# A change to a kernel

A Trainium2 kernel in Tile. Each change is traced through the code before it is run; then its result is given, and at the end why.

## The inputs

From the reference program:

~~~python
kernel_name = 'mk_flamingo_gated_d1_seqx_r8_ae8b08'
~~~

The reference program's inputs, by name, type and shape:

~~~text
x: float32 [128, 64, 128]
ctx_1024: float32 [128, 64, 128]
mask_BxS2_ik0: int32 [128, 64]
g_xattn: float32 [1]
g_ffn: float32 [1]
L0_xattn_WQ: float32 [128, 128]
L0_xattn_WK: float32 [128, 128]
L0_xattn_WV: float32 [128, 128]
L0_xattn_WO: float32 [128, 128]
L0_ffn_gate_w: float32 [8, 128]
L0_ffn_gate_b: float32 [8]
L0_ffn_w1: float32 [8, 128, 128]
L0_ffn_b1: float32 [8, 128]
L0_ffn_w3: float32 [8, 128, 128]
L0_ffn_b3: float32 [8, 128]
L0_ffn_w2: float32 [8, 128, 128]
L0_ffn_b2: float32 [8, 128]
L0_ffn_ws1: float32 [256, 128]
L0_ffn_bs1: float32 [256]
L0_ffn_ws3: float32 [256, 128]
L0_ffn_bs3: float32 [256]
L0_ffn_ws2: float32 [128, 256]
L0_ffn_bs2: float32 [128]
~~~

## The kernel

This version passes the check below.

~~~python
import math
from contextlib import ExitStack
import numpy as np
import concourse.bass as bass
import concourse.tile as tile
from concourse import mybir
F32 = mybir.dt.float32
FR = mybir.dt.float32r
BF = mybir.dt.bfloat16
HP = mybir.dt.float16
I32 = mybir.dt.int32
AF = mybir.ActivationFunctionType
ALU = mybir.AluOpType
AX = mybir.AxisListType
PSUM = bass.MemoryType.PSUM
DRAM = bass.MemoryType.DRAM
NB, S, D = 128, 64, 128
T = NB * S
CB = 8
CT = CB * S
NCH = NB // CB
ST = 2 * CT
NPAIR = 28
ROW = 132
DUMP = 8 * 128
QSC = 16.0
BIG = 60000.0
def constants():
    p = np.arange(128)
    q32 = p % 32
    eye = np.eye(128, dtype=np.float32)
    f, h = {}, {}
    f["ident"] = eye
    f["rsel"] = q32[:, None] == q32[None, :]
    f["rexp"] = (p[:, None] // 32) == np.arange(4)[None, :]
    f["negi"] = -eye
    f["rev"] = (8 - np.arange(8))[None, :] * np.ones((128, 1))
    f["iota"] = p[:, None]
    pr = [(a, b) for a in range(8) for b in range(a + 1, 8)]
    f["elo"] = np.array([a for a, b in pr])[None, :] * np.ones((128, 1))
    f["ehi"] = np.array([b for a, b in pr])[None, :] * np.ones((128, 1))
    f["inv"] = np.full((128, 128), 1.0 / 128.0)
    r = np.arange(128)
    f["osel"] = ((r % 16)[:, None] == np.arange(16)[None, :]) & (r[:, None] < 48)
    f["pc3"] = np.stack([(r >= 1), (r >= 2)], 1)
    f["pc"] = np.stack([(r >= 16), (r >= 32)], 1)
    same = (p[:, None] // 32) == (p[None, :] // 32)
    tri = q32[:, None] > q32[None, :]
    h["fdiag"] = np.where(same & tri, -BIG, 0.0)
    h["irep"] = np.where(q32[:, None] == (np.arange(512)[None, :] % 32), BIG, 0.0)
    kk = np.arange(CT)[None, :] % 64
    k32 = np.arange(32)
    h2 = {}
    h2["frep"] = np.tile(np.where(k32[:, None] > k32[None, :], -BIG, 0.0), (1, CT // 32))
    h2["krep"] = np.where(kk - 32 == k32[:, None], BIG, 0.0)
    h["lstr"] = p[:, None] < p[None, :]
    h["ones"] = np.ones((128, 128))
    off, packs = {}, {}
    for nm, d, dt in (("cf", f, np.float32), ("ch", h, np.float16), ("cm", h2, np.float16)):
        o = 0
        for k, v in d.items():
            off[k] = (nm, o, v.shape[1])
            o += v.shape[1]
        packs[nm] = np.ascontiguousarray(np.concatenate([v.astype(dt) for v in d.values()], 1))
    i = np.zeros((128, 64 + 8), np.int32)
    i[:, :64] = np.arange(64)[None, :] * 128 + p[:, None]
    i[:, 64:] = T + np.arange(8)[None, :] * 128 + p[:, None]
    packs["ci"] = i
    return packs, off
PACKS, OFF = constants()
CENT = np.eye(128, dtype=np.float32) - np.float32(1.0 / 128.0)
OPT = {}
class K:
    def __init__(s, ctx, tc, A, nch):
        s.ctx, s.tc, s.nc, s.A, s.nch = ctx, tc, tc.nc, A, nch
        e = ctx.enter_context
        s.cp = e(tc.tile_pool(name="cp", bufs=1))
        s.dr = e(tc.tile_pool(name="dr", bufs=2, space=DRAM))
        s.steps = {}
        s.st = {c: {} for c in range(nch)}
        s.sx = {e: {} for e in range(nch // 2)}
        s.mvs, s.kins = {}, {}
    def at(s, n, f):
        s.steps.setdefault(n, []).append(f)
    def const(s, n):
        if n == "cent":
            return s.w3[:, 2]
        nm, o, w = OFF[n]
        return s.packs[nm][:, o:o + w]
    def masks(s, i):
        fr, kr = OFF["frep"], OFF["krep"]
        q = s.nc.scalar.dma_start if i == 0 else (lambda a, b: s.sync(a, b, 0))
        q(s.Kx[i][96:128].rearrange("p a b t -> p (a b) t"),
                    s.A["cm"][:, kr[1]:kr[1] + kr[2]].unsqueeze(1).to_broadcast([32, 16, CT]))
        q(s.Qs[i][96:128], s.A["cm"][:, fr[1]:fr[1] + fr[2]].unsqueeze(1).to_broadcast([32, 4, CT]))
    def setup(s):
        nc, A, cp, tp = s.nc, s.A, s.cp, s.tp
        s.Qs, s.Kx, s.Vx, s.oh = [], [], [], []
        for i in range(2):
            s.Qs.append(s.kp.tile([128, 4, CT], HP, tag=f"Qs{i}", name=f"Qs{i}"))
            s.Kx.append(s.kp.tile([128, 4, 4, CT], HP, tag=f"Kx{i}", name=f"Kx{i}"))
            s.Vx.append(s.kp.tile([128, 2 * CB, 4, 36], F32, tag=f"Vx{i}", name=f"Vx{i}"))
            s.oh.append(s.kp.tile([48, 16, 32], BF, tag=f"oh{i}", name=f"oh{i}"))
        s.packs = {}
        s.w3 = cp.tile([128, 3, 128], F32, name="w3s")
        s.packs["cf"] = cp.tile([128, PACKS["cf"].shape[1]], F32, name="cf")
        s.packs["ch"] = cp.tile([128, PACKS["ch"].shape[1]], HP, name="ch")
        s.wts = cp.tile([128, 3, 128], F32, name="wts3")
        s.wv, s.wo, s.wop = s.wts[:, 0], s.wts[:, 1], s.wts[:, 2]
        mi = tp.tile([128, 256], I32, name="mi")
        g2 = tp.tile([128, 2], F32, name="g2")
        m3 = tp.tile([48, 8, 32], I32, name="m3")
        s.load_c(0, 1)
        nc.scalar.dma_start(s.w3, A["wqk"].rearrange("w p d -> p w d"))
        s.load_c(0, 2)
        s.load_x(0)
        s.masks(0)
        nc.sync.dma_start(s.wts, A["wvo"].rearrange("w p d -> p w d"))
        nc.sync.dma_start(s.packs["cf"], A["cf"])
        nc.sync.dma_start(s.packs["ch"], A["ch"])
        nc.sync.dma_start(mi, A["maskT"])
        nc.sync.dma_start(g2, A["g2"])
        nc.sync.dma_start(m3, A["mask3"])
        kv = s.Kx[0].rearrange("p a b t -> p (a b t)").bitcast(F32)
        nc.vector.memset(kv[0:96, 0:2560], 0.0)
        nc.gpsimd.memset(kv[0:96, 2560:4096], 0.0)
        s.vinit(0)
        s.wqc = cp.tile([128, 128], F32, name="wqc")
        s.proj(0, "k")
        s.qkout(0, "k")
        wps = s.po.tile([128, 512], F32, tag="po", name="wps")
        nc.tensor.matmul(wps[:, :128], s.w3[:, 2], s.w3[:, 0], start=True, stop=True)
        nc.vector.tensor_copy(s.wqc, wps[:, :128])
        s.proj(0, "q")
        s.qkout(0, "q")
        s.kin(0)
        s.qin(0)
        s.vproj(0)
        s.vout(0)
        s.vin(0)
        for R in range(4):
            s.stats1(0, R)
        s.rstd(-2)
        s.scale(0)
        s.negb = cp.tile([128, 128], FR, name="negb")
        nc.vector.tensor_copy(s.negb, s.const("negi"))
        s.nm = cp.tile([128, 256], F32, name="nm")
        nc.vector.tensor_scalar(s.nm, mi, 0.0, 1.0 / (math.sqrt(8.0) * QSC * QSC), ALU.is_equal, ALU.mult)
        s.scale2(0)
        s.tg = cp.tile([128, 2], F32, name="tg")
        nc.scalar.activation(s.tg, g2, AF.Tanh)
        s.ones3 = cp.tile([3, 128], BF, name="ones3")
        nc.vector.memset(s.ones3, 1.0)
        s.mf = cp.tile([48, 8, 32], F32, name="mf")
        nc.vector.tensor_scalar(s.mf, m3, 0.0, None, ALU.not_equal)
        s.meanfix(0)
    def vinit(s, i):
        s.nc.gpsimd.memset(s.Vx[i], 0.0)
        for g in range(4):
            s.nc.gpsimd.memset(s.Vx[i][g * 32:g * 32 + 32, :, g, 32:36], 1.0)
    def setup2(s):
        nc = s.nc
        s.masks(1)
        kv = s.Kx[1].rearrange("p a b t -> p (a b t)").bitcast(F32)
        with s.tc.issue_after(s.rx0):
            nc.gpsimd.memset(kv[0:96], 0.0)
            s.vinit(1)
    def load_c(s, c, part=3):
        st = s.st[c]
        for i, (n, a) in enumerate((("cT", "ctxT"), ("xT", "xT"))):
            if part >> i & 1:
                st[n] = s.io.tile([128, CT], F32, tag=n, name=f"{n}{c}")
                s.sync(st[n], s.A[a][:, c * CT:(c + 1) * CT], c - 3)
    def sync(s, dst, src, after=None):
        k = max([a for a in s.kins if after is not None and a <= max(after, 0)], default=None)
        with (ExitStack() if k is None else s.tc.issue_after(s.kins[k])):
            return s.nc.sync.dma_start(dst, src)
    def load_x(s, e):
        st = s.sx[e]
        st["x"] = s.io.tile([128, 8, 128], F32, tag="x", name=f"x{e}", bufs=3)
        s.sync(st["x"], s.A["x"][e * ST:(e + 1) * ST, :].rearrange("(t p) d -> p t d", p=128), 2 * e - 4)
    def proj(s, c, o):
        nc, st = s.nc, s.st[c]
        n, w = ("xT", s.wqc) if o == "q" else ("cT", s.w3[:, 1])
        oh = st[o + "h"] = s.wk.tile([128, CT], HP, tag=o + "h", name=f"{o}h{c}")
        ol = st[o + "l"] = s.wk.tile([128, CT], HP, tag=o + "l", name=f"{o}l{c}")
        p = s.pp.tile([128, 512], F32, tag="pm", name=f"p{o}{c}")
        nc.tensor.matmul(p, w, st[n], start=True, stop=True)
        f = s.wk.tile([128, 512], F32, tag="pf", name=f"f{o}{c}")
        nc.scalar.activation(f, p, AF.Copy, scale=QSC)
        nc.scalar.activation(oh, p, AF.Copy, scale=QSC)
        (nc.gpsimd if c else nc.vector).tensor_tensor(ol, f, oh, ALU.subtract)
    def vproj(s, c):
        nc, st = s.nc, s.st[c]
        st["v"] = s.wk.tile([128, 4, 128], F32, tag="v", name=f"v{c}")
        p = s.pp.tile([128, 4, 128], F32, tag="pm", name=f"pv{c}")
        for j in range(4):
            nc.tensor.matmul(p[:, j], st["cT"][:, j * 128:(j + 1) * 128], s.wv, start=True, stop=True, skip_group_check=True)
        nc.scalar.copy(st["v"], p)
    def qkout(s, c, o):
        st = s.st[c]
        d = st[o + "d"] = s.dr.tile([4, 3, 32, CT], HP, tag=o + "d", name=f"{o}d{c}")
        for part, n in enumerate("hhl" if o == "q" else "hlh"):
            s.nc.sync.dma_start(d[:, part], st[o + n])
    def vout(s, c):
        st = s.st[c]
        st["vd"] = s.dr.tile([4, 128, 128], F32, tag="vd", name=f"vd{c}")
        s.nc.sync.dma_start(st["vd"].rearrange("t p c -> p t c"), st["v"])
    def kin(s, c):
        kx = s.Kx[c % 2]
        for h in range(4):
            k = s.nc.sync.dma_start(kx[h * 24:h * 24 + 24, :, h, :], s.st[c]["kd"][h].rearrange("a (d g) t -> (a d) g t", g=4))
        s.kins[c] = k.ins
    def qin(s, c):
        s.nc.sync.dma_start(s.Qs[c % 2][0:96], s.st[c]["qd"].rearrange("h a (d g) t -> (h a d) g t", g=4))
    def vin(s, c):
        for g in range(4):
            s.nc.sync.dma_start(s.Vx[c % 2][g * 32:(g + 1) * 32, :, g, 0:32],
                                s.st[c]["vd"].rearrange("t (x k) (g c) -> k (t x) g c", k=32, g=4)[:, :, g, :])
    def mv(s, i):
        if i not in s.mvs:
            s.mvs[i] = s.sm.tile([128, 2, 8, 2], F32, tag="mv", name=f"mv{i}", bufs=3)
        return s.mvs[i]
    def stats1(s, e, R):
        if OPT.get("st1act", 0) and e:
            nc, st = s.nc, s.sx[e]
            if R == 0:
                st["m1"] = s.sm.tile([128, 2, 8], F32, tag="m1", name=f"m1{e}")
            m, sl = st["m1"], slice(R * 2, R * 2 + 2)
            jk = s.sm.tile([128, 128], F32, tag="jk", name=f"jk{e}{R}", bufs=1)
            for t in range(R * 2, R * 2 + 2):
                nc.scalar.activation(jk, st["x"][:, t], AF.Copy, accum_out=m[:, 0, t:t + 1])
            nc.gpsimd.tensor_scalar(m[:, 0, sl], m[:, 0, sl], -1.0 / 128, None, ALU.mult)
            for t in range(R * 2, R * 2 + 2):
                nc.scalar.activation(jk, st["x"][:, t], AF.Square, bias=m[:, 0, t:t + 1], accum_out=m[:, 1, t:t + 1])
            nc.gpsimd.tensor_scalar(s.mv(e - 2)[:, 0, sl, 1], m[:, 1, sl], 1.0 / 128, None, ALU.mult)
            return
        s.stats(s.sx[e]["x"], s.mv(e - 2)[:, 0], R, f"a{e}")
    def stats2(s, e, R):
        s.stats(s.sx[e]["x1"], s.mv(e)[:, 1], R, f"b{e}")
    def stats(s, src, mv, R, nm):
        for j in range(R * 2, R * 2 + 2):
            bn = s.sm.tile([128, 6], F32, tag="bn" + nm[0], name=f"bn{nm}{j}")
            s.nc.vector.bn_stats(bn, src[:, j, :])
            s.nc.vector.bn_aggr(mv[:, j, :], bn)
    def rstd(s, i):
        V = s.nc.vector
        sl = slice(0 if i + 2 < s.nch // 2 else 1, 2 if i >= 0 else 1)
        n = sl.stop - sl.start
        v = s.mv(i)[:, sl, :, 1]
        tl = lambda t, dt=F32: s.sm.tile([128, 2, 8], dt, tag="rs" + t, name=f"rs{t}{i}")[:, sl]
        h, gi, y, a = tl("h"), tl("g", I32), tl("y"), tl("a")
        V.tensor_scalar(h, v, 1e-5, 0.5, ALU.add, ALU.mult)
        V.tensor_scalar(gi, h.bitcast(I32), 1, None, ALU.arith_shift_right)
        V.tensor_scalar(y.bitcast(I32), gi, -1.0, float(0x5F3759DF - 0x400000 - 2**31), ALU.mult, ALU.add)
        for _ in range(3):
            V.tensor_tensor(a, y, y, ALU.mult)
            V.tensor_tensor(a, a, h, ALU.mult)
            V.scalar_tensor_tensor(y, a, 1.5, y, ALU.subtract, ALU.mult)
        if sl.start == 0:
            s.sx[i + 2]["r1"] = y[:, 0]
        if sl.stop == 2:
            s.sx[i]["r2"] = y[:, n - 1]
    def scale(s, e):
        nc, st = s.nc, s.sx[e]
        st["rx"] = s.sm.tile([128, 8, 4], F32, tag="rx", name=f"rx{e}")
        i = nc.gpsimd.tensor_tensor(st["rx"], st["r1"].unsqueeze(2).to_broadcast([128, 8, 4]),
                                s.const("rexp").unsqueeze(1).to_broadcast([128, 8, 4]), ALU.mult)
        if e == 0:
            s.rx0 = i.ins
    def scale2(s, e):
        nc, st = s.nc, s.sx[e]
        p = s.pp.tile([128, 512], F32, tag="pm", name=f"psc{e}")
        nc.tensor.matmul(p[:, :32], s.const("rsel"), st["rx"].rearrange("p a b -> p (a b)"), start=True, stop=True)
        st["sc"] = s.sm.tile([128, 32], F32, tag="sc", name=f"sc{e}")
        nc.vector.tensor_tensor(st["sc"], p[:, :32], s.nm[:, e * 32:(e + 1) * 32], ALU.mult)
    def meanfix(s, c):
        nc, st, sx = s.nc, s.st[c], s.sx[c // 2]
        cs = s.sm.tile([128, 16], F32, tag="cs", name=f"cs{c}")
        (nc.gpsimd if OPT.get("mfp", 0) else nc.vector).tensor_reduce(cs, st["cT"].rearrange("p (a k) -> p a k", k=32), AX.X, ALU.add)
        if c % 2 == 0:
            sx["cd"] = s.sm.tile([128, 16], F32, tag="cd", name=f"cd{c}")
        cv = cs.rearrange("p (b h) -> p b h", h=2)
        nc.gpsimd.tensor_tensor(sx["cd"][:, (c % 2) * 8:(c % 2) * 8 + 8], cv[:, :, 1], cv[:, :, 0], ALU.subtract)
    def meanfix2(s, e):
        nc, st = s.nc, s.sx[e]
        p = s.pp.tile([128, 512], F32, tag="pm", name=f"pmf{e}")
        nc.tensor.matmul(p[:, :16], s.wv, st["cd"], start=True, stop=True)
        st["vm"] = s.sm.tile([128, 3, 16], F32, tag="vm", name=f"vm{e}")
        nc.scalar.activation(st["vm"], p[:, :16].unsqueeze(1).to_broadcast([128, 3, 16]), AF.Copy, scale=1.0 / 64.0)
    def meanfix3(s, e):
        nc, st = s.nc, s.sx[e]
        p2 = s.pp.tile([128, 512], F32, tag="pm", name=f"pmg{e}")
        nc.tensor.matmul(p2[:48, :128], st["vm"].rearrange("p a b -> p (a b)"), s.wo, start=True, stop=True)
        tl = lambda t, dt: s.sm.tile([48, 128], dt, tag=t, name=f"{t}{e}", bufs=1)
        w, h1, t1, h2 = tl("w", F32), tl("h1", BF), tl("t1", F32), tl("h2", BF)
        nc.scalar.copy(w, p2[:48, :128])
        pc = s.const("pc")
        nc.gpsimd.tensor_copy(h1, w)
        nc.gpsimd.tensor_scalar(t1, h1, pc[:48, 0:1], None, ALU.mult)
        nc.gpsimd.tensor_tensor(t1, t1, w, ALU.subtract)
        nc.gpsimd.tensor_copy(h2, t1)
        st["w3"] = s.sm.tile([48, 128], BF, tag="w3", name=f"w3{e}")
        nc.gpsimd.tensor_scalar(w, h2, pc[:48, 1:2], None, ALU.mult)
        nc.gpsimd.tensor_tensor(st["w3"], w, t1, ALU.subtract)
    def onehot(s, e):
        s.nc.gpsimd.tensor_tensor(s.oh[e % 2],
                                  s.const("osel")[:48].unsqueeze(2).to_broadcast([48, 16, 32]),
                                  s.mf[:, e, :].unsqueeze(1).to_broadcast([48, 16, 32]), ALU.mult)
    def unit(s, n):
        return n // 6, (n // 3) % 2, n % 3
    def S_(s, n):
        nc = s.nc
        c, Q, u = s.unit(n)
        st = s.st[c]
        qs, kx = s.Qs[c % 2], s.Kx[c % 2]
        p = s.ps.tile([128, 512], F32, tag="S", name=f"S{n}")
        if u == 0:
            for b in range(4):
                t = (Q * 4 + b) * 64
                for g in range(4):
                    nc.tensor.matmul(p[g * 32:g * 32 + 32, b * 128:b * 128 + 128], qs[0:96, g, t:t + 32],
                                     kx[0:96, g, :, t:t + 32], start=(b == 0), stop=False, skip_group_check=True,
                                     tile_position=(0, g * 32))
            nc.tensor.matmul(p, s.const("fdiag"), s.const("irep"), start=False, stop=False, skip_group_check=True)
        else:
            for bb in range(2):
                t = (Q * 4 + (u - 1) * 2 + bb) * 64
                for g in range(4):
                    nc.tensor.matmul(p[g * 32:g * 32 + 32, bb * 256:bb * 256 + 256], qs[:, g, t + 32:t + 64],
                                     kx[:, g, :, t:t + 64], start=(bb == 0), stop=False, skip_group_check=True,
                                     tile_position=(0, g * 32))
        h = 16 if u == 0 else 8
        mx = s.sm.tile([128, 16], FR, tag="mx", name=f"mx{n}", bufs=4)
        nc.vector.tensor_reduce(mx[:, :h], p.rearrange("p (h k) -> p h k", h=h), AX.X, ALU.max)
        st["S", Q, u] = p, mx
    def X_(s, n):
        nc = s.nc
        c, Q, u = s.unit(n)
        st = s.st[c]
        p, mx = st["S", Q, u]
        h = 16 if u == 0 else 8
        nc.tensor.matmul(p, s.negb, mx[:, :h].unsqueeze(2).to_broadcast([128, h, 512 // h]), start=False, stop=True, skip_group_check=True)
        if u < 2:
            for n in ("E", "T"):
                st[n, Q, u] = s.wk.tile([128, 4, 4, 32 + 32 * u], F32, tag=f"{n}{u}", name=f"{n}{u}{c}_{Q}")
        E = st["E", Q, min(u, 1)]
        for b in (range(4) if u == 0 else range(2 * u - 2, 2 * u)):
            k = (((c % 2) * 2 + Q) * 2 + (u > 0)) * 4 + b
            sc = s.sx[c // 2]["sc"][:, k:k + 1]
            src = p[:, b * 128:(b + 1) * 128] if u == 0 else p[:, (b % 2) * 256:(b % 2 + 1) * 256]
            nc.scalar.activation(E[:, b], src.rearrange("p (h k) -> p h k", h=4), AF.Exp, scale=sc)
    def T_(s, c, Q, u):
        st = s.st[c]
        f = lambda n: st[n, Q, min(u, 1)].rearrange("p a b c -> p (a b c)")[:, max(u - 1, 0) * 512:max(u - 1, 0) * 512 + 512]
        s.nc.vector.transpose(f("T"), f("E"))
    def AV(s, c, Q, hf):
        nc, st = s.nc, s.st[c]
        vx, ET = s.Vx[c % 2], st["T", Q, hf]
        if hf == 0:
            st["a", Q] = s.pa.tile([128, 2, 4, 36], F32, tag="A", name=f"A{c}_{Q}")
        a = st["a", Q]
        for h in range(4):
            for kb in range(hf + 1):
                for b in range(4):
                    v = vx[:, (Q * 4 + b) * 2 + kb].rearrange("p g c -> p (g c)")[:, h::4]
                    nc.tensor.matmul(a[b * 32:b * 32 + 32, hf, h], ET[:, b, h, kb * 32:kb * 32 + 32], v,
                                     start=(hf == 0 and h == 0), stop=(hf == 1 and kb == 1 and h == 3),
                                     skip_group_check=True, tile_position=(0, b * 32))
    def N_(s, e, R):
        nc, sx = s.nc, s.sx[e]
        a = s.st[e * 2 + R // 2]["a", R % 2].rearrange("p t h (g c) -> p (t h g) c", c=9)
        r = s.sm.tile([128, 32], F32, tag="rc", name=f"rc{e}_{R}")
        nc.vector.reciprocal(r, a[:, :, 8])
        sx["An", R] = s.wk.tile([128, 2, 128], F32, tag="An", name=f"An{e}_{R}")
        nc.vector.tensor_tensor(sx["An", R].rearrange("p t (w c) -> p (t w) c", c=8), a[:, :, 0:8],
                                r.unsqueeze(2).to_broadcast([128, 32, 8]), ALU.mult)
    def Y_(s, e, R):
        nc, sx = s.nc, s.sx[e]
        p = sx["po", R] = s.po.tile([128, 4, 128], F32, tag="po", name=f"po{e}_{R}")
        for j in range(2):
            nc.tensor.transpose(p[:, j], sx["An", R][:, j], s.const("ident"))
        sx["AT", R] = s.wk.tile([128, 2, 128], F32, tag="AT", name=f"AT{e}_{R}")
        nc.scalar.copy(sx["AT", R], p[:, 0:2])
    def W_(s, e, R):
        nc, st = s.nc, s.sx[e]
        p = st["po", R]
        for j in range(2):
            nc.tensor.matmul(p[:, 2 + j], st["AT", R][:, j], s.wop, start=(j == 0), stop=(j == 1), skip_group_check=True)
        nc.tensor.matmul(p[:, 2], s.oh[e % 2][:, R * 4:R * 4 + 4].rearrange("p b q -> p (b q)"), st["w3"], start=False, stop=True, skip_group_check=True)
        if R == 0:
            st["x1"] = s.wk.tile([128, 8, 128], F32, tag="x1", name=f"x1{e}", bufs=2)
        sl = slice(R * 2, R * 2 + 2)
        nc.vector.scalar_tensor_tensor(st["x1"][:, sl], p[:, 2:4], s.tg[:, 0:1], st["x"][:, sl], ALU.mult, ALU.add)
    def norm2(s, e):
        nc, st = s.nc, s.sx[e]
        r = st["r2"]
        nb = s.sm.tile([128, 8], F32, tag="nb", name=f"nb{e}")
        nc.vector.scalar_tensor_tensor(nb, s.mv(e)[:, 1, :, 0], -1.0, r, ALU.mult, ALU.mult)
        nc.vector.tensor_scalar(nb, nb, 1.0, None, ALU.add)
        st["rw"] = s.wk.tile([128, 8, ROW], F32, tag="rw", name=f"rw{e}", bufs=3)
        for t in range(8):
            nc.scalar.activation(st["rw"][:, t, 0:128], st["x1"][:, t], AF.Identity, bias=nb[:, t:t + 1], scale=r[:, t:t + 1])
    def xpose(s, e, hf):
        nc, st = s.nc, s.sx[e]
        if hf == 0:
            st["xf"] = s.wk.tile([128, ST], F32, tag="xf", name=f"xf{e}")
        p = s.po.tile([128, 4, 128], F32, tag="po", name=f"pt{e}{hf}")
        for j in range(4):
            nc.tensor.transpose(p[:, j], st["rw"][:, hf * 4 + j, 0:128], s.const("ident"))
        nc.scalar.copy(st["xf"][:, hf * 512:hf * 512 + 512], p.rearrange("p a b -> p (a b)"))
    def logits(s, G, e):
        nc, st = s.nc, s.sx[e]
        i = G.index(e)
        p = s.po.tile([128, 512], F32, tag="po", name=f"pg{e}")
        for t in range(8):
            nc.tensor.matmul(p[:, t * 8:t * 8 + 8], st["xf"][:, t * 128:(t + 1) * 128], s.gw, start=True, stop=True, skip_group_check=True)
        if i == 0:
            s.sx[G[0]]["l"] = s.sm.tile([128, 64 * len(G)], F32, tag="gl", name=f"gl{e}", bufs=2)
        nc.scalar.copy(s.sx[G[0]]["l"][:, i * 64:i * 64 + 64], p[:, :64])
    def gate(s, G):
        e = G[0]
        nc, st = s.nc, s.sx[e]
        V = nc.vector
        nt = 8 * len(G)
        tl = lambda n, w=8 * nt, dt=F32: s.sm.tile([128, w], dt, tag="g" + n, name=f"g{n}{e}", bufs=1)
        v8 = lambda t: t.rearrange("p (t e) -> p t e", e=8)
        b8 = lambda t: t.unsqueeze(2).to_broadcast([128, nt, 8])
        l = st["l"]
        eq, oh1, l2, oh2, dx = tl("eq"), tl("o1"), tl("l2"), tl("o2"), tl("dx", 9 * nt)
        m1, k1, m2, k2 = tl("m1", nt), tl("k1", nt), tl("m2", nt), tl("k2", nt)
        rev = s.const("rev").unsqueeze(1).to_broadcast([128, nt, 8])
        V.tensor_reduce(m1, v8(l), AX.X, ALU.max)
        V.tensor_tensor(v8(eq), v8(l), b8(m1), ALU.is_equal)
        V.tensor_tensor(v8(eq), v8(eq), rev, ALU.mult)
        V.tensor_reduce(k1, v8(eq), AX.X, ALU.max)
        V.tensor_tensor(v8(oh1), v8(eq), b8(k1), ALU.is_equal)
        V.scalar_tensor_tensor(l2, oh1, -1e30, l, ALU.mult, ALU.add)
        V.tensor_reduce(m2, v8(l2), AX.X, ALU.max)
        V.tensor_tensor(v8(eq), v8(l2), b8(m2), ALU.is_equal)
        V.tensor_tensor(v8(eq), v8(eq), rev, ALU.mult)
        V.tensor_reduce(k2, v8(eq), AX.X, ALU.max)
        V.tensor_tensor(v8(oh2), v8(eq), b8(k2), ALU.is_equal)
        V.tensor_tensor(oh1, oh1, oh2, ALU.add)
        V.tensor_tensor(v8(dx[:, :8 * nt]), v8(l), b8(m1), ALU.subtract)
        V.tensor_tensor(dx[:, 8 * nt:], m2, m1, ALU.subtract)
        nc.scalar.activation(dx, dx, AF.Exp)
        z, w2, sw = tl("z", nt), tl("w2", nt), tl("sw", nt)
        V.tensor_reduce(z, v8(dx[:, :8 * nt]), AX.X, ALU.add)
        V.reciprocal(z, z)
        V.tensor_scalar(z, z, s.tg[:, 1:2], None, ALU.mult)
        V.tensor_tensor(w2, z, dx[:, 8 * nt:], ALU.mult)
        V.tensor_tensor(sw, k1, k2, ALU.is_lt)
        V.tensor_tensor(m1, w2, z, ALU.subtract)
        V.tensor_tensor(sw, sw, m1, ALU.mult)
        for i, q in enumerate(G):
            rw, f = s.sx[q]["rw"], slice(i * 8, i * 8 + 8)
            V.tensor_tensor(rw[:, :, 128], z[:, f], sw[:, f], ALU.add)
            V.tensor_tensor(rw[:, :, 129], w2[:, f], sw[:, f], ALU.subtract)
            nc.gpsimd.tensor_copy(rw[:, :, 130].bitcast(I32), s.packs["ci"][:, q * 8:q * 8 + 8])
            nc.gpsimd.memset(rw[:, :, 131], 0.0)
        ph = s.sm.tile([128, nt, NPAIR], HP, tag="ph", name=f"ph{e}")
        m = v8(oh1)
        o = 0
        for a in range(7):
            n = 7 - a
            nc.gpsimd.tensor_tensor(ph[:, :, o:o + n], m[:, :, a + 1:8], m[:, :, a:a + 1].to_broadcast([128, nt, n]), ALU.mult)
            o += n
        st["ph"] = ph
    def route(s, G):
        e, nt = G[0], 8 * len(G)
        nc, st = s.nc, s.sx[e]
        V = nc.vector
        R = s.rt
        ph = st["ph"]
        p = s.po.tile([128, nt + 1, NPAIR], F32, tag="po", name=f"pp{e}")
        one = s.const("ones")
        nc.tensor.matmul(p[:, 1:], one, ph[:, 0:1].to_broadcast([128, nt, NPAIR]), start=True, stop=False, skip_group_check=True)
        for t in range(1, nt):
            nc.tensor.matmul(p[:, t + 1:], one, ph[:, t:t + 1].to_broadcast([128, nt - t, NPAIR]), start=False, stop=False, skip_group_check=True)
        nc.tensor.matmul(p[:, 0:nt], s.const("lstr"), ph, start=False, stop=True, skip_group_check=True)
        pr = s.sm.tile([128, nt + 1, NPAIR], F32, tag="rp", name=f"rp{e}", bufs=1)
        nc.scalar.copy(pr, p)
        p = pr
        tl = lambda n, w=NPAIR, dt=F32: s.sm.tile([128, w], dt, tag="r" + n, name=f"r{n}{e}", bufs=1)
        cn, ov, ni, n = tl("cn"), tl("ov"), tl("ni", dt=I32), tl("n")
        cmc, dab, bc, np_, en = tl("cmc"), tl("dab"), tl("bc"), tl("np"), tl("en")
        V.tensor_tensor(cmc, R["cap"], R["c"], ALU.subtract)
        V.tensor_tensor(cn, R["c"], p[:, nt], ALU.add)
        V.tensor_tensor(ov, p[:, nt], cmc, ALU.subtract)
        V.tensor_scalar(ni, ov, 127.0, 0.0, ALU.add, ALU.max)
        V.tensor_scalar(ni, ni, 7, None, ALU.arith_shift_right)
        V.tensor_copy(n, ni)
        sa, sb = R["sa"], R["sb"]
        V.tensor_copy(sa[:, 16:], n)
        for k in (1, 2, 4, 8, 16):
            V.tensor_tensor(sb[:, 16:], sa[:, 16:], sa[:, 16 - k:16 - k + NPAIR], ALU.add)
            sa, sb = sb, sa
        V.scalar_tensor_tensor(np_, sa[:, 16:], R["na"], n, ALU.add, ALU.subtract)
        bb = tl("bb")
        V.scalar_tensor_tensor(bb, np_, 128.0, R["cap"], ALU.mult, ALU.subtract)
        V.tensor_tensor(dab, R["A"], bb, ALU.subtract)
        V.tensor_tensor(bc, bb, R["c"], ALU.add)
        b8 = lambda t: t.unsqueeze(1).to_broadcast([128, nt, NPAIR])
        ad = s.sm.tile([128, nt, NPAIR], F32, tag="rad", name=f"rad{e}", bufs=1)
        lt = s.sm.tile([128, nt, NPAIR], F32, tag="rlt", name=f"rlt{e}", bufs=1)
        V.tensor_tensor(lt, p[:, 0:nt], b8(cmc), ALU.is_lt)
        V.tensor_tensor(ad, p[:, 0:nt], b8(bc), ALU.add)
        nc.gpsimd.tensor_tensor(lt, lt, b8(dab), ALU.mult)
        nc.gpsimd.tensor_tensor(ad, ad, lt, ALU.add)
        nc.gpsimd.tensor_tensor(ad, ad, ph, ALU.mult)
        sl = tl("sl", nt)
        V.tensor_reduce(sl, ad, AX.X, ALU.add)
        st["slot"] = s.sm.tile([128, nt], I32, tag="slot", name=f"slot{e}")
        V.tensor_copy(st["slot"], sl)
        V.scalar_tensor_tensor(en, n, 0.0, dab, ALU.is_gt, ALU.mult)
        V.tensor_tensor(R["A"], R["A"], en, ALU.subtract)
        V.tensor_tensor(en, np_, n, ALU.add)
        ge = tl("ge")
        V.tensor_scalar(ge, np_, s.const("iota"), None, ALU.is_le)
        V.scalar_tensor_tensor(ge, en, s.const("iota"), ge, ALU.is_gt, ALU.mult)
        V.tensor_tensor(R["own"], R["own"], ge, ALU.add)
        V.tensor_copy(R["c"], cn)
        V.scalar_tensor_tensor(R["cap"], n, 128.0, R["cap"], ALU.mult, ALU.add)
        V.tensor_tensor(R["na"], R["na"], sa[:, 16 + NPAIR - 1:16 + NPAIR], ALU.add)
    def scatter(s, G, e):
        nc, st = s.nc, s.sx[e]
        o = G.index(e) * 8
        slot = s.sx[G[0]]["slot"]
        for t in range(8):
            i = nc.gpsimd.indirect_dma_start(out=s.xb[:, :], out_offset=bass.IndirectOffsetOnAxis(ap=slot[:, o + t:o + t + 1], axis=0),
                                             in_=st["rw"][:, t], in_offset=None)
            s.tc.declare_no_dep(i.ins, group="rows", reason="every token has a slot of its own")
            s.tc.add_to_no_dep_group("rows", i.ins)
    def setup3(s):
        nc, A, cp = s.nc, s.A, s.cp
        s.packs["ci"] = cp.tile([128, 72], I32, name="ci")
        s.sync(s.packs["ci"], A["ci"], 0)
        gw = s.tp.tile([128, 8], F32, name="gwr")
        gb = s.tp.tile([1, 8], F32, name="gbr")
        s.sync(gw, A["gwT"], 0)
        s.sync(gb, A["gate_b"].rearrange("(o n) -> o n", o=1), 0)
        p = s.pp.tile([128, 512], F32, tag="pm", name="pgw")
        nc.tensor.matmul(p[:, :8], s.const("cent"), gw, start=True, stop=False)
        nc.tensor.matmul(p[:, :8], s.const("inv")[0:1], gb, start=False, stop=True)
        s.gw = cp.tile([128, 8], F32, name="gw")
        nc.scalar.copy(s.gw, p[:, :8])
        s.rt = {k: cp.tile([128, w], F32, tag="rt" + k, name="rt" + k)
                for k, w in (("c", NPAIR), ("cap", NPAIR), ("A", NPAIR), ("own", NPAIR), ("na", 1), ("sa", 16 + NPAIR), ("sb", 16 + NPAIR))}
        for t in s.rt.values():
            nc.gpsimd.memset(t, 0.0)
        pad = s.wk.tile([128, 8, ROW], F32, tag="rw", name="pad", bufs=3)
        nc.gpsimd.memset(pad, 0.0)
        nc.gpsimd.tensor_copy(pad[:, :, 130].bitcast(I32), s.packs["ci"][:, 64:72])
        s.NP = (s.nch * CT + NPAIR * 127) // 128
        s.xb = s.dr.tile([s.NP * 128, ROW], F32, name="xb", bufs=1)
        s.pad = pad
    def prefill(s, i):
        if i < s.NP:
            n = min(8, s.NP - i)
            s.sync(s.xb[i * 128:(i + n) * 128].rearrange("(j p) w -> p j w", p=128), s.pad[:, :n], 1 + i // 40)
        else:
            s.sync(s.A["out"][T:T + DUMP].rearrange("(j p) w -> p j w", p=128), s.pad[:, :, 0:128], 2)
    def shared_w(s):
        nc, A, cp = s.nc, s.A, s.cp
        wr = s.wk.tile([128, 512], F32, tag="pf", name="swr")
        br = s.wk.tile([1, 512], F32, tag="sbr", name="sbr", bufs=1)
        b2 = s.sm.tile([48, 128], F32, tag="w", name="sb2f", bufs=1)[0:3]
        s.sw2 = cp.tile([128, 2, 128], F32, name="sw2")
        s.sync(wr, A["ws13T"], 1)
        s.sync(br, A["bs13"], 1)
        s.sync(s.sw2, A["ws2T"].rearrange("(f p) d -> p f d", p=128), 1)
        s.sync(b2, A["bs2"].rearrange("(o n) -> o n", o=1).to_broadcast([3, 128]), 1)
        p = s.pp.tile([128, 512], F32, tag="pm", name="psw")
        nc.tensor.matmul(p, s.const("cent"), wr, start=True, stop=False)
        nc.tensor.matmul(p, s.const("inv")[0:1], br, start=False, stop=True)
        s.swh = cp.tile([128, 512], FR, name="swh")
        s.swl = cp.tile([128, 512], FR, name="swl")
        for m in range(2):
            w = slice(m * 256, m * 256 + 256)
            nc.scalar.activation(s.swh[:, w], p[:, w], AF.Copy, scale=1.0 - 0.5 * m)
            nc.vector.scalar_tensor_tensor(s.swl[:, w], p[:, w], 1.0 - 0.5 * m, s.swh[:, w].bitcast(F32), ALU.mult, ALU.subtract)
        s.sb3 = cp.tile([3, 128], BF, name="sb3")
        h1, t1, h2 = [s.sm.tile([48, 128], d, tag=t, name=f"sb{t}", bufs=1)[0:3] for t, d in (("h1", BF), ("t1", F32), ("h2", BF))]
        pc = s.const("pc3")[0:3]
        nc.vector.tensor_copy(h1, b2)
        nc.vector.scalar_tensor_tensor(t1, h1, pc[:, 0:1], b2, ALU.mult, ALU.subtract)
        nc.vector.tensor_copy(h2, t1)
        nc.vector.scalar_tensor_tensor(s.sb3, h2, pc[:, 1:2], t1, ALU.mult, ALU.subtract)
    def shs(s, e, hf):
        nc, st = s.nc, s.sx[e]
        xs = st["xf"][:, hf * 512:hf * 512 + 512]
        h = st["sh", hf] = s.wk.tile([128, 512], FR, tag="sh", name=f"sh{e}{hf}")
        l = st["sl", hf] = s.wk.tile([128, 512], FR, tag="sl", name=f"sl{e}{hf}")
        nc.scalar.copy(h, xs)
        nc.gpsimd.tensor_tensor(l, xs, h.bitcast(F32), ALU.subtract)
    def sha(s, e, hf, f):
        nc, st = s.nc, s.sx[e]
        h, l = st["sh", hf], st["sl", hf]
        pp = []
        for m in range(2):
            w = slice(m * 256 + f * 128, m * 256 + f * 128 + 128)
            p = s.po.tile([128, 512], F32, tag="po", name=f"sa{e}{hf}{f}{m}")
            nc.tensor.matmul(p, s.swh[:, w], h, start=True, stop=False)
            nc.tensor.matmul(p, s.swh[:, w], l, start=False, stop=False)
            nc.tensor.matmul(p, s.swl[:, w], h, start=False, stop=True)
            pp.append(p)
        a = s.wk.tile([128, 512], F32, tag="sg", name=f"sg{e}{hf}{f}")
        nc.scalar.activation(a, pp[0], AF.Tanh, scale=0.5)
        g = st["hh", hf, f] = s.wk.tile([128, 512], F32, tag=f"hh{f}", name=f"shh{e}{hf}{f}", bufs=1)
        nc.vector.scalar_tensor_tensor(a, a, 1.0, pp[0], ALU.add, ALU.mult)
        nc.scalar.copy(g, pp[1])
        nc.gpsimd.tensor_tensor(g, a, g, ALU.mult)
    def shz(s, e, hf):
        nc, st = s.nc, s.sx[e]
        z = s.po.tile([128, 4, 128], F32, tag="po", name=f"sz{e}{hf}")
        for t in range(4):
            for f in range(2):
                nc.tensor.matmul(z[:, t], st["hh", hf, f][:, t * 128:(t + 1) * 128], s.sw2[:, f], start=(t == 0 and f == 0), stop=False, skip_group_check=True)
        nc.tensor.matmul(z, s.ones3, s.sb3.unsqueeze(1).to_broadcast([3, 4, 128]), start=False, stop=True, skip_group_check=True)
        sl = slice(hf * 4, hf * 4 + 4)
        x1 = st["x1"][:, sl]
        nc.vector.scalar_tensor_tensor(x1, z, s.tg[:, 1:2], x1, ALU.mult, ALU.add)
        c = e * 2 + hf
        nc.sync.dma_start(s.A["out"][c * CT:(c + 1) * CT].rearrange("(t p) d -> p t d", p=128), x1)
    def routed_all(s):
        nc, A, tc = s.nc, s.A, s.tc
        E = mybir.EngineType
        with ExitStack() as x:
            cp = x.enter_context(tc.tile_pool(name="rcp", bufs=1, reuse_waits="tile"))
            wk = x.enter_context(tc.tile_pool(name="rwk", bufs=3, reuse_waits="tile"))
            px = x.enter_context(tc.tile_pool(name="rpx", bufs=2, space=PSUM, reuse_waits="tile"))
            ident = s.const("ident")
            wr = cp.tile([128, 2048], F32, name="rwr")
            br = cp.tile([1, 2048], F32, name="rbr")
            wh = cp.tile([128, 2048], FR, name="rwh")
            wl = cp.tile([128, 2048], FR, name="rwl")
            w2 = cp.tile([128, 1024], F32, name="rw2")
            b2 = cp.tile([128, 1024], F32, name="rb2")
            nc.sync.dma_start(wr, A["w13T"])
            nc.sync.dma_start(br, A["b13"])
            nc.sync.dma_start(w2.rearrange("p (e d) -> p e d", e=8), A["w2T"].rearrange("e p d -> p e d"))
            nc.sync.dma_start(b2, A["b2"].rearrange("(o e) d -> o (e d)", o=1).to_broadcast([128, 1024]))
            for j in range(4):
                w = slice(j * 512, j * 512 + 512)
                p = px.tile([128, 512], F32, tag="a", name=f"prw{j}")
                nc.tensor.matmul(p, s.const("cent"), wr[:, w], start=True, stop=False)
                nc.tensor.matmul(p, s.const("inv")[0:1], br[:, w], start=False, stop=True)
                nc.scalar.copy(wh[:, w], p)
                nc.vector.tensor_tensor(wl[:, w], p, wh[:, w].bitcast(F32), ALU.subtract)
            ep = cp.tile([128, 2], F32, name="rep")
            tmp = cp.tile([128, NPAIR], F32, name="rtmp")
            for j, n in enumerate(("elo", "ehi")):
                nc.vector.tensor_tensor(tmp, s.rt["own"], s.const(n), ALU.mult)
                nc.vector.tensor_reduce(ep[:, j:j + 1], tmp, AX.X, ALU.add)
            p = px.tile([128, 512], F32, tag="x", name="pep", bufs=1)
            for j in range(2):
                nc.tensor.transpose(p[0:1, j * 128:(j + 1) * 128], ep[:, j:j + 1], ident)
            et = cp.tile([1, 128, 2], I32, name="ret")
            nc.vector.tensor_copy(et.rearrange("p i j -> p j i"), p[0:1, :256].rearrange("p (j i) -> p j i", j=2))
            adds = []
            for g in range(0, s.NP, 4):
                n = min(4, s.NP - g)
                pg = wk.tile([128, 4, ROW], F32, tag="pg", name=f"pg{g}")
                nc.sync.dma_start(pg[:, :n], s.xb[g * 128:(g + n) * 128].rearrange("(j p) w -> p j w", p=128))
                _, ee = nc.values_load_multi_w_load_instructions(
                    et[0:1, g:g + n].rearrange("p i j -> p (i j)"), engines=(E.PE, E.DVE), min_val=0, max_val=7,
                    skip_runtime_bounds_check_because="an expert's number, one of eight by construction")
                p = px.tile([128, 4, 128], F32, tag="x", name=f"px{g}", bufs=1)
                for i in range(n):
                    nc.tensor.transpose(p[:, i], pg[:, i, 0:128], ident)
                xh = wk.tile([128, 4, 128], FR, tag="xh", name=f"xh{g}")
                xl = wk.tile([128, 4, 128], FR, tag="xl", name=f"xl{g}")
                nc.scalar.copy(xh[:, :n], p[:, :n])
                nc.vector.tensor_tensor(xl[:, :n], p[:, :n], xh[:, :n].bitcast(F32), ALU.subtract)
                for i in range(n):
                    r, q = pg[:, i], g + i
                    a = px.tile([128, 2, 2, 128], F32, tag="a", name=f"pa{q}")
                    for j in range(2):
                        w = bass.ds(ee[i * 2 + j] * 256, 256)
                        for k, (u, v) in enumerate(((xh, wh), (xl, wh), (xh, wl))):
                            nc.tensor.matmul(a[:, j], u[:, i], v[:, w], start=(k == 0 and j == 0), stop=(k == 2), skip_group_check=True)
                    sg = wk.tile([128, 2, 128], F32, tag="sg", name=f"sg{q}")
                    nc.scalar.activation(sg, a[:, :, 0], AF.Silu)
                    h = wk.tile([128, 2, 128], F32, tag="h", name=f"h{q}")
                    for j in range(2):
                        nc.vector.scalar_tensor_tensor(h[:, j], a[:, j, 1], r[:, 128 + j:129 + j], sg[:, j], ALU.mult, ALU.mult)
                    ht = px.tile([128, 2, 128], F32, tag="ht", name=f"pht{q}")
                    for j in range(2):
                        nc.tensor.transpose(ht[:, j], h[:, j], ident)
                    hs = wk.tile([128, 2, 128], F32, tag="hs", name=f"hs{q}")
                    nc.scalar.copy(hs, ht)
                    y = px.tile([128, 128], F32, tag="y", name=f"py{q}")
                    for j in range(2):
                        nc.tensor.matmul(y, hs[:, j], w2[:, bass.ds(ee[i * 2 + j] * 128, 128)], start=(j == 0), stop=(j == 1))
                    o1 = wk.tile([128, 128], F32, tag="o1", name=f"o1{q}")
                    o2 = wk.tile([128, 128], F32, tag="o2", name=f"o2{q}", bufs=8)
                    nc.vector.scalar_tensor_tensor(o1, b2[:, bass.ds(ee[i * 2] * 128, 128)], r[:, 128:129], y, ALU.mult, ALU.add)
                    nc.vector.scalar_tensor_tensor(o2, b2[:, bass.ds(ee[i * 2 + 1] * 128, 128)], r[:, 129:130], o1, ALU.mult, ALU.add)
                    ins = nc.gpsimd.indirect_dma_start(out=A["out"][:, :], out_offset=bass.IndirectOffsetOnAxis(ap=r[:, 130:131].bitcast(I32), axis=0),
                                                       in_=o2, in_offset=None, compute_op=ALU.add)
                    for z in adds[-7:]:
                        tc.declare_no_dep(ins.ins, z, reason="rows of different tokens")
                    adds.append(ins.ins)
    def plan(s):
        L = lambda f, *a: (lambda: f(*a))
        N = s.nch * 6
        NE = s.nch // 2
        at = s.at
        P = dict(T=2, AV=3, N=3, Y=4, W=5, st=5, rs=6, n2=6, xp=8, lg=9, ga=10, ro=13, sc=15, sh=9, shd=6, f1=3, z=5,
                 S2=-8, S3=4, pf=6, sw=8, x1=-2, lx=22, s1=18, scl=6, oh=2, mf=1,
                 lc=18, pk=12, pq=11, ko=11, qo=10, vp=9, vo=8, mn=8, ki=7, qi=7, vi=4)
        P.update({k: v for k, v in OPT.items() if k in P})
        for n in range(N):
            c, Q, u = s.unit(n)
            at(n, L(s.S_, n))
            at(n + 1, L(s.X_, n))
            at(n + P["T"], L(s.T_, c, Q, u))
            if u != 1:
                at(n + P["AV"], L(s.AV, c, Q, u // 2))
            if u == 2:
                e, R = c // 2, (c % 2) * 2 + Q
                at(n + P["N"], L(s.N_, e, R))
                at(n + P["Y"], L(s.Y_, e, R))
                at(n + P["W"], L(s.W_, e, R))
                at(n + P["st"], L(s.stats2, e, R))
        for e in range(NE):
            b = e * 12 + 11
            at(b + P["rs"], L(s.rstd, e))
            at(b + P["n2"], L(s.norm2, e))
            at(b + P["xp"], L(s.xpose, e, 0))
            at(b + P["xp"], L(s.xpose, e, 1))
            G = [e & ~1, e | 1] if (e | 1) < NE - 2 else [e]
            at(b + P["lg"], L(s.logits, G, e))
            if e == G[-1]:
                at(b + P["ga"], L(s.gate, G))
                at(b + P["ro"], L(s.route, G))
                for q in G:
                    at(b + P["sc"], L(s.scatter, G, q))
            for hf in range(2):
                v = b + P["sh"] + P["shd"] * hf
                at(v, L(s.shs, e, hf))
                at(v + 1, L(s.sha, e, hf, 0))
                at(v + P["f1"], L(s.sha, e, hf, 1))
                at(v + P["z"], L(s.shz, e, hf))
            v = e * 12
            if e:
                at(max(v - P["lx"], P["x1"]), L(s.load_x, e))
                for R in range(4):
                    at(max(v - P["s1"] + R, P["x1"] + 2 + R), L(s.stats1, e, R))
                at(v - P["scl"], L(s.scale, e))
                at(v - P["scl"] + 2, L(s.scale2, e))
                at(v - P["oh"], L(s.onehot, e))
            at(v + P["mf"], L(s.meanfix2, e))
            at(v + P["mf"] + 1, L(s.meanfix3, e))
        if NE > 1:
            at(P["x1"] + 6, L(s.rstd, -1))
        for c in range(1, s.nch):
            v = c * 6
            at(v - P["lc"], L(s.load_c, c))
            at(v - P["pk"], L(s.proj, c, "k"))
            at(v - P["pq"], L(s.proj, c, "q"))
            at(v - P["ko"], L(s.qkout, c, "k"))
            at(v - P["qo"], L(s.qkout, c, "q"))
            at(v - P["vp"], L(s.vproj, c))
            at(v - P["vo"], L(s.vout, c))
            at(v - P["mn"], L(s.meanfix, c))
            at(v - P["ki"], L(s.kin, c))
            at(v - P["qi"], L(s.qin, c))
            at(v - P["vi"], L(s.vin, c))
        at(P["S2"], L(s.setup2))
        at(P["S3"], L(s.setup3))
        NP = (s.nch * CT + NPAIR * 127) // 128
        for k, i in enumerate([*range(0, NP, 8), NP]):
            at(P["pf"] + k, L(s.prefill, i))
        at(P["sw"], L(s.shared_w))
    def run(s):
        with ExitStack() as x:
            e = x.enter_context
            s.ps = e(s.tc.tile_pool(name="ps", bufs=OPT.get("ps", 3), space=PSUM))
            s.pa = e(s.tc.tile_pool(name="pa", bufs=1, space=PSUM))
            s.pp = e(s.tc.tile_pool(name="pp", bufs=1, space=PSUM))
            s.po = e(s.tc.tile_pool(name="po", bufs=OPT.get("po", 3), space=PSUM))
            s.kp = e(s.tc.tile_pool(name="kp", bufs=1))
            s.io = e(s.tc.tile_pool(name="io", bufs=2))
            s.wk = e(s.tc.tile_pool(name="wk", bufs=2))
            s.sm = e(s.tc.tile_pool(name="sm", bufs=2))
            with s.tc.tile_pool(name="tp", bufs=1) as s.tp:
                s.setup()
                s.onehot(0)
                s.plan()
                for n in sorted(s.steps):
                    for f in s.steps[n]:
                        f()
        s.routed_all()
def body(nc, tc, nch=NCH, **A):
    with ExitStack() as ctx:
        K(ctx, tc, A, nch).run()
def layout(i):
    g = {n[7:] if n.startswith("L0_ffn_") else n: np.asarray(v) for n, v in i.items()}
    WQ, WK, WV, WO = [g["L0_xattn_" + n] for n in ("WQ", "WK", "WV", "WO")]
    x, c, m = g["x"].reshape(T, D), g["ctx_1024"].reshape(T, D), g["mask_BxS2_ik0"]
    a = dict(x=x.reshape(32, 4, 2, 32, D).transpose(0, 2, 1, 3, 4).reshape(T, D), xT=x.T, ctxT=c.T, mask=m, maskT=np.tile(m.reshape(8, 4, 4, 2, 32).transpose(4, 0, 1, 3, 2).reshape(32, 256), (4, 1)), mask3=np.tile(m.reshape(8, 16, 64)[:, :, :32].transpose(1, 0, 2), (3, 1, 1)),
             g2=np.tile(np.concatenate([g["g_xattn"], g["g_ffn"]])[None, :], (128, 1)))
    a["wqk"] = np.stack([w.reshape(128, 4, 4, 8).transpose(0, 2, 3, 1).reshape(128, 128) for w in (WQ, WK)] + [CENT])
    o4 = WO.reshape(4, 4, 8, 128)
    a["wvo"] = np.stack([WV.reshape(128, 4, 4, 8).transpose(0, 1, 3, 2).reshape(128, 128),
                         o4.transpose(0, 2, 1, 3).reshape(128, 128), o4.transpose(1, 0, 2, 3).reshape(128, 128)])
    a["gwT"], a["gate_b"] = g["gate_w"].T, g["gate_b"]
    a["ws13T"] = np.concatenate([g["ws1"].T, g["ws3"].T], 1)
    a["bs13"] = np.concatenate([g["bs1"], g["bs3"]])[None, :]
    a["ws2T"], a["bs2"] = g["ws2"].T, g["bs2"]
    a["w13T"] = np.stack([g["w1"], g["w3"]], 1).reshape(2048, 128).T
    a["b13"] = np.stack([g["b1"], g["b3"]], 1).reshape(1, 2048)
    a["w2T"], a["b2"] = g["w2"].transpose(0, 2, 1), g["b2"]
    a = {n: np.ascontiguousarray(v) for n, v in a.items()}
    a.update(PACKS)
    return a
def unlay(o):
    return o[:T].reshape(32, 2, 4, 32, D).transpose(0, 2, 1, 3, 4).reshape(NB, S, D)
def kernel(**inputs):
    import concourse.bacc as bacc
    from concourse.bass_utils import run_bass_kernel_spmd
    nc = bacc.Bacc("TRN2", target_bir_lowering=False, num_devices=1)
    arrays, aps = {}, {}
    for n, v in layout(inputs).items():
        arrays[f"in_{n}_dram"] = v
        aps[n] = nc.dram_tensor(f"in_{n}_dram", v.shape, mybir.dt.from_np(v.dtype), kind="ExternalInput").ap()
    aps["out"] = nc.dram_tensor("out_0_dram", (T + DUMP, D), F32, kind="ExternalOutput").ap()
    with tile.TileContext(nc, schedule_with_timeline_sim=True) as tc:
        body(nc, tc, **aps)
    r = run_bass_kernel_spmd(nc, [arrays], core_ids=[0])
    return unlay(r.results[0]["out_0_dram"])
~~~

## The check

Each version is built for the chip and then run in the instruction-level simulator with its race detector on. The run must end, and the outputs must be finite and agree with the reference within bounds. A version can fail by a data race, a semaphore race, a deadlock, NaN or inf, wrong values, a read of memory that it has not written, or a refusal by the build. The simulator fills memory that was never written with NaN and refuses most reads of bytes that still belong to an earlier tile. Tile gives a tile its slot at its first write; tiles of one tag take their slots in the order in which the code first writes them, while other ready work may be reordered; a deadlock over slots is found when the kernel is built.

## Change 1, to the kernel above

~~~diff
--- before.py
+++ after.py
@@ -587,9 +587,19 @@
         nc.vector.scalar_tensor_tensor(t1, h1, pc[:, 0:1], b2, ALU.mult, ALU.subtract)
         nc.vector.tensor_copy(h2, t1)
         nc.vector.scalar_tensor_tensor(s.sb3, h2, pc[:, 1:2], t1, ALU.mult, ALU.subtract)
+    def park(s, e):
+        st = s.sx[e]
+        for n in ("xf", "x1"):
+            st[n + "d"] = s.dr.tile([128, ST], F32, name=f"{n}d{e}", bufs=1)
+            s.nc.sync.dma_start(st[n + "d"], st[n] if n == "xf" else st[n].rearrange("p a b -> p (a b)"))
+    def unpark(s, e, hf):
+        st, w = s.sx[e], slice(hf * 512, hf * 512 + 512)
+        for n, t in (("xf", "xT"), ("x1", "cT")):
+            st[n, hf] = s.io.tile([128, CT], F32, tag=t, name=f"{n}l{e}{hf}")
+            s.nc.sync.dma_start(st[n, hf], st[n + "d"][:, w])
     def shs(s, e, hf):
         nc, st = s.nc, s.sx[e]
-        xs = st["xf"][:, hf * 512:hf * 512 + 512]
+        xs = st["xf", hf] if ("xf", hf) in st else st["xf"][:, hf * 512:hf * 512 + 512]
         h = st["sh", hf] = s.wk.tile([128, 512], FR, tag="sh", name=f"sh{e}{hf}")
         l = st["sl", hf] = s.wk.tile([128, 512], FR, tag="sl", name=f"sl{e}{hf}")
         nc.scalar.copy(h, xs)
@@ -619,7 +629,7 @@
                 nc.tensor.matmul(z[:, t], st["hh", hf, f][:, t * 128:(t + 1) * 128], s.sw2[:, f], start=(t == 0 and f == 0), stop=False, skip_group_check=True)
         nc.tensor.matmul(z, s.ones3, s.sb3.unsqueeze(1).to_broadcast([3, 4, 128]), start=False, stop=True, skip_group_check=True)
         sl = slice(hf * 4, hf * 4 + 4)
-        x1 = st["x1"][:, sl]
+        x1 = st["x1", hf].rearrange("p (a b) -> p a b", b=128) if ("x1", hf) in st else st["x1"][:, sl]
         nc.vector.scalar_tensor_tensor(x1, z, s.tg[:, 1:2], x1, ALU.mult, ALU.add)
         c = e * 2 + hf
         nc.sync.dma_start(s.A["out"][c * CT:(c + 1) * CT].rearrange("(t p) d -> p t d", p=128), x1)
@@ -707,7 +717,7 @@
         N = s.nch * 6
         NE = s.nch // 2
         at = s.at
-        P = dict(T=2, AV=3, N=3, Y=4, W=5, st=5, rs=6, n2=6, xp=8, lg=9, ga=10, ro=13, sc=15, sh=9, shd=6, f1=3, z=5,
+        P = dict(T=2, AV=3, N=3, Y=4, W=5, st=5, rs=6, n2=6, xp=8, lg=9, ga=10, ro=13, sc=15, sh=9, shd=6, df=2, dd=5, dl=3, f1=3, z=5,
                  S2=-8, S3=4, pf=6, sw=8, x1=-2, lx=22, s1=18, scl=6, oh=2, mf=1,
                  lc=18, pk=12, pq=11, ko=11, qo=10, vp=9, vo=8, mn=8, ki=7, qi=7, vi=4)
         P.update({k: v for k, v in OPT.items() if k in P})
@@ -737,8 +747,15 @@
                 at(b + P["ro"], L(s.route, G))
                 for q in G:
                     at(b + P["sc"], L(s.scatter, G, q))
+            late = NE - 1 - e if e < NE - 1 and e >= NE - 1 - OPT.get("ndef", 3) else 0
+            w = b + P["sh"]
+            if late:
+                at(b + P["xp"], L(s.park, e))
+                w = NE * 12 - 1 + P["df"] + late * P["dd"]
+                for hf in range(2):
+                    at(w + P["shd"] * hf - P["dl"], L(s.unpark, e, hf))
             for hf in range(2):
-                v = b + P["sh"] + P["shd"] * hf
+                v = w + P["shd"] * hf
                 at(v, L(s.shs, e, hf))
                 at(v + 1, L(s.sha, e, hf, 0))
                 at(v + P["f1"], L(s.sha, e, hf, 1))
~~~

### Trace

1. The diff, in order.
 - `park`: new DRAM tiles `xfd{e}` and `x1d{e}`, [128, 1024] F32, each filled by one sync DMA from `xf` and `x1`.
 - `unpark`: per half, two [128, 512] F32 tiles in pool `io`, under tags `xT` and `cT` (bufs=2), each loaded from the DRAM tiles.
 - `shs`: reads `st["xf", hf]` if present.
 - `shz`: reads and updates `st["x1", hf]`, viewed as [128, 4, 128], if present.
 - `plan` constants: adds df=2, dd=5, dl=3.
 - `plan` loop: for e with `late` non-zero, the shared-expert chain (shs, sha, sha, shz) moves to the end. This touches tags `sh`, `sl`, `sg` (bufs=2), `hh0`, `hh1` (bufs=1) and PSUM tag `po` (bufs=3).

2. Which e are late. NCH = 128/8 = 16, so NE = 8. The condition `e < 7 and e >= 4` gives e = 4, 5, 6 with late = 3, 2, 1. With `w = NE * 12 - 1 + 2 + late * 5`, e=6 gets w=102, e=5 gets 107 and e=4 gets 112. For e=7, w = 95+9 = 104. Early e, such as e=3, keep w = 47+9 = 56.

3. Are the parked data complete? For e=4, `park` is appended at 59+8 = 67 after both `xpose` calls of that step. The last `W_` runs at 64 and writes `x1`. The parked `xf` is therefore the full transpose and `x1` is the pre-FFN residual. `unpark` slices `[:, w]` with w = hf*512. In the flattened (8, 128) layout, 512 columns are tiles hf*4..hf*4+3, which equals the old `sl`. The keys `("xf", hf)` are written at w + 6*hf - 3 and read at w + 6*hf. Contents and names agree.

4. Do the new tiles fit tags `xT` and `cT`? Both are [128, CT] F32 like the loads, so the SBUF size does not grow. The last `load_c` is at 90-18 = 72 and its last reader, `meanfix(15)`, is at 82. The first unpark is at 99, so the input stream is finished. Operands are SBUF to DRAM and back on sync, without cast, which is legal.

5. When does each chain run now? Values of v = w + 6*hf:
 - (6,0) 102; (7,0) 104; (5,0) 107; (6,1) 108; (7,1) 110; (4,0) 112; (5,1) 113; (4,1) 118.
 - f=0 `sha` at v+1: 103, 105, 108, 109, 111, 113, 114, 119.
 - f=1 `sha` at v+3: 105, 107, 110, 111, 113, 115, 116, 121.
 - `shz` at v+5: 107, 109, 112, 113, 115, 117, 118, 123.
 In the earlier part, e.g. (3,0) v=56 and (3,1) v=62, each chain ends at v+5 before the next `sha` at v+7. At the end the chains overlap.

6. Does the overlap matter for `hh0`? The tile is `tag=f"hh{f}"`, bufs=1, first written by `nc.scalar.copy(g, pp[1])`, last read in `shz`. So the copy for (7,0) at 105 needs `shz(6,0)` at 107, later in the code. Other ready work may pass it, so this alone need not stop. What the blocked copy keeps is its PSUM operand: `pp[1]`, one of three `po` slots, cannot be released before the copy reads it. `pp[0]` is freed by the Tanh and the `scalar_tensor_tensor` into `a`, neither of which needs `hh`.

7. `po` by hand, steps 105 to 109. Within a step the calls run in order of e.
 - 105: `sha(6,0,1)` writes a free `hh1` and releases both slots. `sha(7,0,0)`: pp[1] is held, waiting for shz(6,0).
 - 107: `shz(6,0)` takes z in a free slot; `hh0`, `hh1` of (6,0) are released. The copy for (7,0) proceeds. `sha(7,0,1)` finds `hh1` free and finishes.
 - 108: `sha(5,0,0)`: pp[1] is held, since `hh0` belongs to (7,0) until 109. Held: 1. `route([7])` takes and releases one slot.
 - 109: `sha(6,1,0)`: pp[0] passes, pp[1] is held until `hh0` of (5,0) has been written and read. Held: 2. `shz(7,0)` takes the third slot and finishes, releasing (7,0)'s `hh0` and `hh1`. The (5,0) copy runs. Held: 1.

8. Steps 110 to 112.
 - 110: `sha(5,0,1)`: `hh1` was released by shz(7,0), so it is written and both `po` slots come back. Held: 1, the pp[1] of (6,1,0), whose copy needs `shz(5,0)`.
 - 111, e=6: `sha(6,1,1)`: pp[0] passes. pp[1]'s copy needs `hh1`, occupied by (5,0) until `shz(5,0)`. Held: 2.
 - 111, e=7: `sha(7,1,0)`: pp[0] takes the last slot and returns it after the Tanh and the multiply. pp[1] takes it next. Its copy needs `hh0` after (6,1), thus `shz(6,1)` at 113. Held: 3 of 3.
 - 112, e=5: `shz(5,0)`: `z = s.po.tile(..., tag="po")` needs a slot; none is free.

9. Can anything break this ring? The z of (5,0) waits for a pp[1] to be released. The pp[1] of (6,1,0) waits for `hh0`, which only `shz(5,0)` frees; that of (6,1,1) waits for `hh1`, freed by the same call; that of (7,1,0) waits behind (6,1)'s `hh0`. Could z be written ahead of the pp[1] of (7,1,0)? Tiles of one tag are first written in code order, and 111 precedes 112. Could the matmuls of `sha(7,1,0)` be stalled so that the slot stays free? That would not help, because z must still come after them. `OPT` is empty, so po=3 holds. The slot cycle closes.

10. Does an input of `sha(7,1,0)` change the picture? Its `sh` tile reuses the slot of (5,0), whose last reader `sha(5,0,1)` at 110 is complete. So its pp tiles do get written, and the cycle stands.

11. Remaining places. In `io`, the `cT` tile for (4,0) at 109 is the fourth of two slots and waits for the second, (5,0), which `shz(5,0)` reads at 112; it joins the same stall. The new `dr` tiles state no tag; how the default is formed for a dictionary target is not shown. Ordering of `park` against `unpark` in DRAM: the Trainium skill's DMA page says that two DMAs on one queue are not ordered without a completion wait, and that a dependent DMA must wait on the first one's semaphore. Both go through the same tracked tile, so Tile derives that wait. No race comes from it.

12. Weighing. Values, names, shapes and space agree. The overlapping tail chains leave three `pp[1]` tiles holding all `po` slots while each waits for an `hh` slot that only a later `po` tile can free. This follows from fixed tag order, so it holds on every schedule and should be found when the kernel is built. The forecast is a deadlock over slots.

Verdict before the run: it deadlocks (chance of passing: 4 in 100).

### Result

The version deadlocked.

~~~text
DeadlockException: Deadlock detected!
Tile x1l40_7171 (needed by I-7172, InstDMACopy from kernel.py::599) is waiting for a slot of tag 'cT' of pool 'io' (bufs=2); all of that tag's slots are held by x1l50_6967, x1l61_6986.
Tile shh610_7183 (needed by I-7185, InstTensorCopy from kernel.py::622) is waiting for a slot of tag 'hh0' of pool 'wk' (bufs=1); all of that tag's slots are held by shh500_7102.
Tile shh611_7255 (needed by I-7257, InstTensorCopy from kernel.py::622) is waiting for a slot of tag 'hh1' of pool 'wk' (bufs=1); all of that tag's slots are held by shh501_7213.
Tile sh51_7303 (needed by I-7305, InstTensorCopy from kernel.py::605) is waiting for a slot of tag 'sh' of pool 'wk' (bufs=2); all of that tag's slots are held by sh40_7273, sh71_7241.
Tile sa7101_7263 (needed by I-7264, InstMatmult from kernel.py::614) is waiting for a slot of tag 'po' of pool 'po' (bufs=3); all of that tag's slots are held by sa6101_7177, sa6111_7249, sa7100_7259.
Tile sg710_7267 (needed by I-7268, InstActivation from kernel.py::619) is waiting for a slot of tag 'sg' of pool 'wk' (bufs=2); all of that tag's slots are held by sg610_7181, sg611_7253.
If the tiles on a line above must be live at the same time, raise bufs= for their tag or give some of them another tag.
  line 847, in kernel: with tile.TileContext(nc, schedule_with_timeline_sim=True) as tc:
~~~

## Trying a fix

Steps 8 and 9 found it: `sa6101` and `sa6111` hold `po`, awaiting `hh0` from `shh500` and `hh1` from `shh501`. The third holder is `sa7100`, starved of `sg` by `sg610` and `sg611`; `sa7101` queues. `df=2, dd=5` overlaps the chains, so these constants must serialize them.

~~~diff
--- before.py
+++ after.py
@@ -718,5 +718,5 @@
         NE = s.nch // 2
         at = s.at
-        P = dict(T=2, AV=3, N=3, Y=4, W=5, st=5, rs=6, n2=6, xp=8, lg=9, ga=10, ro=13, sc=15, sh=9, shd=6, df=2, dd=5, dl=3, f1=3, z=5,
+        P = dict(T=2, AV=3, N=3, Y=4, W=5, st=5, rs=6, n2=6, xp=8, lg=9, ga=10, ro=13, sc=15, sh=9, shd=6, df=9, dd=12, dl=3, f1=3, z=5,
                  S2=-8, S3=4, pf=6, sw=8, x1=-2, lx=22, s1=18, scl=6, oh=2, mf=1,
                  lc=18, pk=12, pq=11, ko=11, qo=10, vp=9, vo=8, mn=8, ki=7, qi=7, vi=4)
~~~

Chains now start at 104, 110, 116, 122, 128, 134, 140 and 146; each `shz` at v+5 precedes the next `sha` at v+7, so `hh`, `sg` and `po` always free backwards. The third `io` pair, at 125, follows `shz(6,0)` at 121. No tile or byte is added. The remaining risk is a fault in the parked DRAM copies, which the deadlock may have hidden; names and slices agree, so a pass is expected. Chance of passing: 91 in 100.

The patched version passed the check.

The run confirms the cause and forecast: with `df=9, dd=12` the build finds no slot ring and the values agree, though the patched version was not run on a chip. The patch cures the fault for the check, keeps the parking and deferral, and gives up the interleaving of the tail chains. "these constants must serialize them" is too strong: the formula for `w` could do it too. No other place needs mending.

## Why change 1 failed

The deciding rule, stated with the check, is that tiles of one tag are first written in code order. The `z` of `shz(5,0)` (112) therefore comes after both `po` tiles of `sha(7,1,0)` (111), although `shz(5,0)` is the call that would free `hh0` and `hh1`. Before the change each `shz` at v+5 preceded the next `sha` at v+7, so the reader that frees a slot always came first.

On a chip. The build stops while the instructions are being ordered, so no program exists and nothing reaches a chip.

The trace in hindsight. Steps 7 to 9 decided it. Step 8 is false in "returns it after the Tanh and the multiply. pp[1] takes it next": `sg` has two slots, held by `sg610` and `sg611`, so `sa7100`, a pp[0], keeps the slot and `sa7101` gets none. Step 9 repeats it in "that of (7,1,0) waits behind (6,1)'s `hh0`": it waits for `po`. Step 10's "So its pp tiles do get written" is false for the pp[1]. Step 12's "three `pp[1]` tiles" is two pp[1] and one pp[0], and the latter waits for `sg`. The ring through `shz(5,0)` is the same otherwise. The message bears out step 11's `cT` wait. It lists no wait in pool `dr`, whose default tag step 11 left open, and the patched version passed with those tiles unchanged.

To carry over. When chains that share tags with few slots are moved to new steps, list every call in code order and check that the reader that frees a slot comes before the next writers can fill a tag that this reader needs, the PSUM tag `po` here. Count the slots of every scratch tag on the way, `sg` here, because it decides which tiles hold the PSUM slots.
